# A change to a kernel

A Trainium2 kernel in Tile. Each change is traced through the code before it is run; then its result is given, and at the end why.

## The inputs

From the reference program:

~~~python
kernel_name = 'mk_conv_seq_d2_conv_nchw128_68a323'
~~~

The reference program's inputs, by name, type and shape:

~~~text
x: float32 [4, 128, 128, 128]
L0_conv_ln1_g: float32 [128]
L0_conv_ln1_b: float32 [128]
L0_conv_w_qkv: float32 [128, 384]
L0_conv_w_out: float32 [128, 128]
L0_conv_b_out: float32 [128]
L0_conv_ln2_g: float32 [128]
L0_conv_ln2_b: float32 [128]
L0_conv_w_p0: float32 [128, 256]
L0_conv_b_p0: float32 [256]
L0_conv_dw_k: float32 [256, 1, 5, 5]
L0_conv_bn_g: float32 [256]
L0_conv_bn_b: float32 [256]
L0_conv_w_p2: float32 [256, 128]
L0_conv_b_p2: float32 [128]
L1_conv_w1: float32 [128, 128, 3, 3]
L1_conv_w2: float32 [128, 128, 3, 3]
L1_conv_gamma1: float32 [128]
L1_conv_beta1: float32 [128]
L1_conv_gamma2: float32 [128]
L1_conv_beta2: float32 [128]
~~~

## The kernel

This version passes the check below. Parts that the changes do not touch are left out, as marked.

~~~python
from contextlib import ExitStack, nullcontext
import concourse.bass as bass
import concourse.tile as tile
from concourse import bass_isa, mybir
from concourse.masks import make_identity
from concourse._compat import with_exitstack
F32 = mybir.dt.float32
F8 = mybir.dt.float8e4
AF = mybir.ActivationFunctionType
ALU = mybir.AluOpType
AX = mybir.AxisListType
P = 128
HEADS = 4
HD = P // HEADS
RS = 16
STEP = RS - 2
NR = (P - RS) // STEP + 1
NT = RS * RS
RB = 4
LB = 8
NBLK = P // RB
NU2 = NBLK // 2
QW = P + 2
LN_EPS = 1e-5
BN_EPS = 1e-5
ROUND = 12582912.0
N_TAPS = 25
MAX_SCORE = 64.0
GR = 16
CW = P // 2
KD = 2 * (GR + 4)
NCK = 8
MANUAL = {mybir.EngineType.PE, mybir.EngineType.Activation, mybir.EngineType.DVE, mybir.EngineType.SP}
def row_chunks(start, stop, n=RB):
    return [(r, min(n, stop - r)) for r in range(start, stop, n)]
# ... lines 36 to 63 left out
):
    nc = tc.nc
    B = x.shape[0]
    PSUM = bass.MemoryType.PSUM
    tag = "s" if safe else "f"
    const = ctx.enter_context(tc.tile_pool(name=f"const_{tag}", bufs=1))
    dram = ctx.enter_context(
        tc.tile_pool(name=f"dram_{tag}", bufs=1, space=bass.MemoryType.DRAM)
    )
    xf_d = [dram.tile([P, P * P], F32, name=f"xf_d{b}") for b in range(B)]
    y2_d = [dram.tile([P + 4, 2, 2 * P, CW], F32, name=f"y2_d{b}") for b in range(B)]
    cv_d = [dram.tile([P // GR, 2 * P, GR * P], F32, name=f"cv_d{b}") for b in range(B)]
    dw_d = dram.tile([2 * NCK, KD, 3, 16 * 32], F32, name="dw_d")
    pad_d = dram.tile([2 * GR + 3, 7, 2 * P], F32, name="pad_d")
    band_d = dram.tile([32, 3, KD, 2 * P], F32, name="band_d")
    c1_d = [dram.tile([P, P * P], F32, name=f"c1_d{b}") for b in range(B - 1)]
    id_d = [dram.tile([P, P * P], F32, name=f"id_d{b}") for b in range(B)]
    def vector(v, name):
        n = v.shape[0] // P
        t = const.tile([P, n], F32, name=name)
        nc.sync.dma_start(out=t, in_=v.rearrange("(h p) -> p h", p=P))
        return t
    nc.scalar.preload_act_table_set("natural_log_exp_and_others")
    ident = const.tile([P, P], F32, name="ident")
    make_identity(nc, ident)
    ones = const.tile([P, HD], F32, name="ones")
    nc.vector.memset(ones, 1.0)
    eps_t = const.tile([P, 1], F32, name="eps_t")
    nc.vector.memset(eps_t, LN_EPS)
    mhalf = const.tile([P, 2], F32, name="mhalf")
    nc.vector.memset(mhalf, -0.5)
    wqkv = const.tile([P, 3 * P], F32, name="wqkv")
    nc.sync.dma_start(out=wqkv, in_=w_qkv)
    g1, b1 = vector(ln1_g, "g1"), vector(ln1_b, "b1")
    wo = const.tile([P, P], F32, name="wo")
# ... lines 99 to 101 left out
    wp0 = const.tile([P, 2, P], F32, name="wp0")
    nc.sync.dma_start(out=wp0, in_=w_p0.rearrange("p (h m) -> p h m", h=2))
    bp0 = vector(b_p0, "bp0")
    with (
        tc.tile_pool(name=f"prep_{tag}", bufs=1) as prep,
        tc.tile_pool(name=f"ps_p_{tag}", bufs=1, space=PSUM) as ps_p,
    ):
        center = prep.tile([P, P], F32, name="center")
        nc.vector.tensor_scalar(center, ident, -1.0 / P, None, ALU.add)
        nc.vector.tensor_scalar(wqkv[:, :P], wqkv[:, :P], float(HD) ** -0.5, None, ALU.mult)
        pb = ps_p.tile([P, 8], F32, name="pb")
        qb = const.tile([P, 1], F32, name="qb")
        nc.tensor.matmul(pb[:, 0:1], wqkv[:, :P], b1, start=True, stop=True)
        nc.vector.tensor_copy(qb, pb[:, 0:1])
        bv = prep.tile([P, 1], F32, name="bv")
# ... lines 117 to 120 left out
        for h in range(2):
            nc.tensor.matmul(pb[:, 3 + h : 4 + h], wp0[:, h, :], b2, start=True, stop=True)
        nc.vector.tensor_tensor(bp0, pb[:, 3:5], bp0, ALU.add)
        nc.vector.tensor_scalar(wqkv, wqkv, g1, None, ALU.mult)
        nc.vector.tensor_scalar(wp0, wp0, g2, None, ALU.mult)
        for w in (wqkv, wp0.rearrange("p h m -> p (h m)")):
            n = w.shape[1]
            pw = ps_p.tile([P, 3 * P], F32, name="pw")
            nc.tensor.matmul(pw[:, :n], center, w, start=True, stop=True)
            nc.vector.tensor_copy(w, pw[:, :n])
    quad = const.tile([P, HEADS], F32, name="quad")
    nc.vector.tensor_reduce(quad, ident.rearrange("p (q d) -> p q d", d=32), AX.X, ALU.add)
    bands = [(b, i) for b in range(B) for i in range(NR)]
    units = [(b, 0, P // GR) for b in range(B - 1)] + [(B - 1, g, n) for g, n in ((0, 4), (4, 2), (6, 2))]
    sctx = ctx.enter_context(ExitStack())
    st0 = sctx.enter_context(tc.tile_pool(name=f"st0_{tag}", bufs=1)).tile(
        [P, NCK, 2, 4, len(units), 6], F32, name="st0"
    )
    with ExitStack() as actx:
        pool = lambda name, bufs, **k: actx.enter_context(
            tc.tile_pool(name=f"{name}_{tag}", bufs=bufs, **k)
        )
        rp, op = pool("rp", 2), pool("op", 2)
        y2p, up, cp = pool("y2p", 1), pool("up", 3), pool("cp", 2)
        work, dev, xnp, xfp = pool("work", 1), pool("dev", 2), pool("xnp", 3), pool("xfp", 2)
        rowp = pool("rowp", 4, space=bass.MemoryType.DRAM)
        small = pool("small", 6)
        ps_s, ps_o, ps_m = (pool(n, k, space=PSUM) for n, k in (("ps_s", 1), ("ps_o", 1), ("ps_m", 3)))
        bctx = actx.enter_context(ExitStack())
        pool = lambda name, bufs: bctx.enter_context(tc.tile_pool(name=f"{name}_{tag}", bufs=bufs))
        xp, yp, sums = pool("xp", 2), pool("yp", 2), pool("sums", 1)
        att, attn_t, attn_v = pool("att", 2 if safe else 4), pool("attn_t", 2), pool("attn_v", 2)
        y2t = [[y2p.tile([P, RB, 2, CW], F32, name=f"y2_{h}{n}") for n in range(2)] for h in range(2)]
        stores = []
        xb, xr, yr, qs, kr, ob = {}, {}, {}, {}, {}, {}
        def scratch(n):
            return up.tile([P, 32 * CW], F32, name="u")[:, :n]
        def band_matrices():
            held = {}
            def zeros():
                zero = scratch(2 * 2 * 2 * CW)
                nc.gpsimd.memset(zero, 0.0)
                held["taps"] = taps = scratch(2 * P)[:N_TAPS]
                nc.sync.dma_start(out=taps, in_=dw_k.rearrange("c o i j -> (o i j) c"))
                n = (2 * GR + 3) * 7 * 2 * P // P
                nc.sync.dma_start(
                    out=pad_d.rearrange("y x c -> (y x c)").rearrange("(p n) -> p n", p=P),
                    in_=zero[:, :n],
                )
                held["zero"] = zero
            def edges(b):
                for d in (y2_d[b][0:2], y2_d[b][P + 2 :]):
                    nc.sync.dma_start(
                        out=d.rearrange("r e c x -> (r e c x)").rearrange("(p n) -> p n", p=P),
                        in_=held["zero"],
                    )
            def padded_taps():
                for dy in range(5):
                    nc.sync.dma_start(
                        out=pad_d[GR - 1 + dy, 1:6, :], in_=held["taps"][5 * dy : 5 * dy + 5, :]
                    )
            def by_outputs(ro):
                for eo in range(2):
                    nc.sync.dma_start(
                        out=band_d[2 * ro + eo].rearrange("s (r e) c -> s r (e c)", e=2),
                        in_=bass.AP(
                            pad_d.tensor,
                            pad_d[GR - 1 - ro, 1 - eo, 0:1].offset,
                            [[4 * P, 3], [7 * 2 * P, GR + 4], [1, 4 * P]],
                        ),
                    )
            def load(c, s):
                by_m = scratch(32 * 64)[:KD].rearrange("p (m c) -> p m c", m=32)
                nc.sync.dma_start(
                    out=by_m, in_=band_d[:, s, :, c : c + 64].rearrange("m p c -> p m c")
                )
                held[c, s] = by_m
            def turn(c, s, half):
                if half == 0:
                    held["c"] = scratch(32 * 64)[:KD]
# ... lines 201 to 211 left out
            def several(*steps):
                def run_all():
                    for s in steps:
                        s()
                return run_all
# ... lines 217 to 227 left out
        def quantised(n, w):
            q = const.tile([P, 9, P], F8, name=f"wq{n}")
            ks = const.tile([P, 1], F32, name=f"kscale{n}")
            wq.append(q)
            kscale.append(ks)
            held = {}
            def load():
                held["w"] = scratch(9 * P)
                nc.sync.dma_start(out=held["w"], in_=w)
            def largest():
                am = small.tile([P, 1], F32, name="am", bufs=2)
                nc.vector.tensor_reduce(am, held["w"], AX.X, ALU.max, apply_absolute_value=True)
                held["row"] = row = rowp.tile([4, 256], F32, name="row")
                store(row[0:1, :P].rearrange("a p -> p a"), am)
            def spread():
                row = held["row"]
                held["am"] = dev.tile([P, 256], F32, name="rstd")[:, :P]
                nc.sync.dma_start(out=held["am"], in_=bass.AP(row.tensor, row.offset, [[0, P], [1, P]]))
            def scales():
                alpha = held["alpha"] = small.tile([P, 1], F32, name="alpha", bufs=2)
                nc.vector.tensor_reduce(alpha, held["am"], AX.X, ALU.max)
                nc.vector.tensor_scalar(alpha, alpha, 1e-12, None, ALU.add)
                nc.vector.tensor_scalar(ks, alpha, 1.0 / 105.0, None, ALU.mult)
                held["ra"] = small.tile([P, 1], F32, name="ra", bufs=2)
                nc.vector.reciprocal(held["ra"], alpha)
            def clip():
                nc.vector.tensor_scalar(held["w"], held["w"], held["ra"], 1.0, ALU.mult, ALU.min)
            def widen():
                nc.vector.tensor_scalar(held["w"], held["w"], -1.0, 7.0, ALU.max, ALU.mult)
            def to_int():
                nc.vector.tensor_scalar(held["w"], held["w"], ROUND, None, ALU.add)
            def to_f8():
                nc.vector.tensor_scalar(
                    q.rearrange("p t o -> p (t o)"), held["w"], ROUND, None, ALU.subtract, saturate=False
                )
            def clip_all():
                scales()
                clip()
            return [load, largest, spread, clip_all, widen, to_int, to_f8]
        def normalise(src, n):
            held = {}
            w = n // 4
            def squares():
                held["sq"] = sq = work.tile([P, LB * P], F32, name="sq")
                nc.scalar.activation(sq[:, :n], src(), AF.Square)
            def variance():
                ps = ps_m.tile([P, 2, 256], F32, name="pm")
# ... lines 275 to 280 left out
                held["rstd"] = rstd = dev.tile([P, 256], F32, name="rstd")
# ... lines 282 to 287 left out
            def deviation():
                rstd = held.pop("rstd")[:, :w]
                nc.scalar.activation(rstd, rstd, AF.Ln, bias=eps_t)
                nc.scalar.activation(rstd, rstd, AF.Exp, scale=-0.5)
                held["row"] = row = rowp.tile([4, 256], F32, name="row")
                nc.scalar.dma_start(out=row[:, :w], in_=rstd[0:P:32, :])
            def spread():
                row = held.pop("row")
                held["xn"] = xn = xnp.tile([P, LB * P], F32, name="xn")
                nc.sync.dma_start(
                    out=xn[:, :n].rearrange("p (q w) -> p q w", q=4),
                    in_=bass.AP(row.tensor, row.offset, [[0, P], [256, 4], [1, w]]),
                )
            def scaled():
                xn = held.pop("xn")
                halves = [xn[:, hh * n // 2 : (hh + 1) * n // 2] for hh in range(2)]
                for hh, t in enumerate(halves):
                    nc.vector.tensor_tensor(t, t, src()[:, hh * n // 2 : (hh + 1) * n // 2], ALU.mult)
                return halves
            return squares, variance, deviation, spread, scaled
        def store(out, in_):
            stores.append((out, in_))
        def flush(n, engine=nc.sync):
            for out, in_ in stores[:n]:
                engine.dma_start(out=out, in_=in_)
            del stores[:n]
        def rows_of(t, r, n):
            return t[:, r : r + n, :].rearrange("p r c -> p (r c)")
        def windows(a, n):
            a = a[:, : n * P]
            return bass.AP(a.tensor, a.offset, [a.ap[0], [STEP, NR], [P, n], [1, RS]])
        def load_rows(pool, name, t, r, n):
            b, i = bands[t]
            xt = pool.tile([P, LB * P], F32, name=name)
            nc.sync.dma_start(
                out=xt[:, : n * P].rearrange("p (r c) -> p r c", c=P),
                in_=x[b, :, i * STEP + r : i * STEP + r + n, :],
            )
            return xt
        def row_blocks(t):
            return row_chunks(0 if bands[t][1] == 0 else 2, RS, LB)
        def load_ahead(t, n):
            if t + 1 < len(bands):
                nxt = row_blocks(t + 1)[n]
                xb[t + 1, nxt[0]] = load_rows(xp, "xt", t + 1, *nxt)
        def ln1_begin(t):
            b, i = bands[t]
            qs[t] = yp.tile([P, RS, P], F32, name="q")
            if i:
                nc.gpsimd.tensor_copy(rows_of(qs[t], 0, 2), rows_of(qs[t - 1], RS - 2, 2))
            for held, name in ((yr, "yr"), (kr, "kr")):
                held[t] = yp.tile([P, NR, RS, RS], F32, name=name)
                if i:
                    nc.gpsimd.tensor_copy(
                        held[t][:, :, 0:2, :], held[t - 1][:, :, RS - 2 :, :]
                    )
        def ln1_chunks(t):
            chunks = []
            for at, (r, n) in enumerate(row_blocks(t)):
                held = {}
                squares, variance, deviation, spread, scaled = normalise(lambda r=r, n=n: xb[t, r][:, : n * P], n * P)
                def second(r=r, n=n, at=at, held=held, scaled=scaled):
                    held["xn"] = scaled()
                    load_ahead(t, at)
                    for hh in range(2):
                        nc.gpsimd.tensor_copy(
                            yr[t][:, :, r + hh * n // 2 : r + (hh + 1) * n // 2, :],
                            windows(held["xn"][hh], n // 2),
                        )
                def project(m, hh, r=r, n=n // 2, held=held):
                    r = r + hh * n
                    pm = ps_m.tile([P, 512], F32, name="pm")
# ... lines 360 to 374 left out
        def post_begin(t):
            b, i = bands[t]
            rows = RS if i == NR - 1 else STEP
            o = ob[t]
            if i:
                nc.gpsimd.tensor_tensor(o[:, 0:2, :], o[:, 0:2, :], ob[t - 1][:, RS - 2 :, :], ALU.add)
                nc.gpsimd.tensor_scalar(o[:, 0:2, :], o[:, 0:2, :], 0.5, 1.0, ALU.mult, ALU.mult)
            seam = o[:, :rows, STEP : STEP * NR].rearrange("p r (j c) -> p r j c", c=STEP)[:, :, :, 0:2]
            nc.gpsimd.tensor_scalar(seam, seam, 0.5, 1.0, ALU.mult, ALU.mult)
        def finished(t):
            return row_chunks(0, RS if bands[t][1] == NR - 1 else STEP, LB)
        def fetch(t, n):
            xr[t, n] = load_rows(rp, "xr", t, *finished(t)[n])
        def post_chunks(t):
            b, i = bands[t]
            chunks = []
            for at, (r, n) in enumerate(finished(t)):
# ... lines 392 to 395 left out
                def project(hh, r=r, n=n, at=at, held=held):
                    if hh == 0:
                        held["xf"] = xfp.tile([P, LB * P], F32, name="xf")
                    px = slice(hh * n // 2 * P, (hh + 1) * n // 2 * P)
                    pm = ps_m.tile([P, 512], F32, name="pm")
# ... lines 401 to 410 left out
                def second(held=held, scaled=scaled):
                    held["xn"] = scaled()
                def p0(h, hh, r=r, n=n // 2, held=held):
                    row = i * STEP + r + hh * n
                    pm = ps_m.tile([P, 512], F32, name="pm")
# ... lines 416 to 420 left out
                    nc.scalar.activation(
                        y[:, :n],
                        pm[:, : n * P].rearrange("p (r c e) -> p r e c", r=n, e=2),
                        AF.Identity, bias=bp0[:, h : h + 1],
                    )
                    store(
                        y2_d[b][row + 2 : row + n + 2, :, h * P : (h + 1) * P, :].rearrange(
                            "r e p x -> p (r e) x"
                        ),
# ... lines 430 to 435 left out
            return chunks
        def weights(wt, k, jj, n, dma):
            for half in range(2):
                dma(
                    out=wt[64 * half : 64 * half + KD].rearrange("p s c m -> p s (c m)"),
                    in_=dw_d[2 * k + half, :, :, 256 * jj : 256 * (jj + n)],
                )
        def conv_steps(n, ahead=2, rest=None):
            b, g0, ng = units[n]
            nc_ = min(8, 32 // ng)
            tiles = [(k, jj, c) for k in range(NCK) for jj in range(2) for c in range(0, 8, nc_)]
            steps, U, W = [], {}, {}
            nj = nc_ // 4
            def load(at):
                k, jj, c = tiles[at]
                if rest:
                    W[k, jj] = rest[0][k][:, :, 8 * jj : 8 * jj + 8, :]
                    ut = rest[1].tile([P, ng * nc_ * CW], F32, name="u")
                else:
                    if c == 0:
                        W[k, jj] = up.tile([P, 3, 8, 32], F32, name="w")
                        weights(W[k, jj], k, jj, 1, nc.sync.dma_start)
                    ut = up.tile([P, 32 * CW], F32, name="u")[:, : ng * nc_ * CW]
                U[at] = ut = ut.rearrange("p (g c x) -> p g c x", g=ng, c=nc_)
                for half in range(2):
                    ch = 32 * k + 16 * half + 8 * jj + c
                    for a, z in ((0, GR), (GR, GR + 4)):
                        nc.sync.dma_start(
                            out=ut[64 * half + 2 * a : 64 * half + 2 * z].rearrange(
                                "p g c x -> p g (c x)"
                            ),
                            in_=bass.AP(
                                y2_d[b].tensor,
                                y2_d[b][GR * g0 + a, 0, ch, 0:1].offset,
                                [[2 * P * CW, 2 * (z - a)], [GR * 2 * 2 * P * CW, ng], [1, nc_ * CW]],
                            ),
                        )
            def products(at):
                k, jj, c0 = tiles[at]
                ut, wt = U.pop(at), W[k, jj]
                if rest:
                    sc = ps_s.tile([P, 2, 2, NT], F32, name=f"sc{at % 2}")
                    pc = [
                        sc[:, half].rearrange("p a n -> p (a n)")[:, : nj * ng * CW].rearrange(
                            "p (j g x) -> p j g x", j=nj, g=ng
                        )
                        for half in range(2)
                    ]
                else:
                    pc = [ps_m.tile([P, nj, ng, CW], F32, name="pm") for _ in range(2)]
                for j in range(nj):
                    for s, (a, z) in ((1, (0, CW)), (0, (1, CW)), (2, (0, CW - 1))):
                        for half in range(2):
                            hs = slice(64 * half, 64 * half + KD)
                            for q in range(4):
                                c = 4 * j + q
                                nc.tensor.matmul(
                                    pc[half][32 * q : 32 * q + 32, j, :, a:z],
                                    wt[hs, s, c0 + c, :], ut[hs, :, c, a + s - 1 : z + s - 1],
                                    start=(s == 1), stop=(s == 2),
                                )
                for half in range(2):
                    cv = (rest[1] if rest else cp).tile([P, nj, ng, CW], F32, name=f"c{half}")
                    nc.scalar.copy(
                        cv.rearrange("p j g x -> p (j g x)"), pc[half].rearrange("p j g x -> p (j g x)")
                    )
                    for j in range(nj):
                        nc.vector.bn_stats(
                            st0[:, k, half, 2 * jj + c0 // 4 + j, n, :], cv[:, j].rearrange("p g x -> p (g x)")
                        )
                        ch = 32 * k + 16 * half + 8 * jj + c0 + 4 * j
                        store(
                            bass.AP(
                                cv_d[b].tensor,
                                cv_d[b][g0, ch, 0:1].offset,
                                [[CW, P], [2 * P * GR * P, ng], [1, CW]],
                            ),
                            cv[:, j],
                        )
            def begin():
                for at in range(ahead):
                    load(at)
            steps.append(begin)
            for at in range(len(tiles)):
                def one(at=at):
                    if at + ahead < len(tiles):
                        load(at + ahead)
                    products(at)
                steps.append(one)
            return steps
        def attention(t):
            b, i = bands[t]
            S = {}
            def begin():
                ob[t] = op.tile([P, RS, P], F32, name="ob")
            def queries(j, hs, r=0, n=RS):
                return qs[t][hs, r : r + n, j * STEP : j * STEP + RS]
            def region(src, j):
                return src[t][:, j].rearrange("p r c -> p (r c)")
            def values_in(j):
                two = range(j, min(j + 2, NR))
                pv = ps_m.tile([P, 2, 2, P], F32, name="pm")
                for m in range(len(two)):
                    for c in range(2):
                        nc.tensor.matmul(
                            pv[:, m, c, :], region(yr, j + m)[:, c * P : (c + 1) * P], wqkv[:, 2 * P :],
                            start=True, stop=True,
                        )
                v = attn_v.tile([P, 2, 2, P], F32, name="v")
                nc.scalar.copy(v[:, : len(two)], pv[:, : len(two)])
                for m in range(len(two)):
                    S["v", j + m] = v[:, m]
            def scores(j):
                sc = [ps_s.tile([P, 2, 2, NT], F32, name=f"sc{p}") for p in range(2)]
# ... lines 550 to 558 left out
                for p in range(2):
                    pt = att.tile([P, 2, 2, NT], F32, name="pt")
                    nc.scalar.activation(pt, sc[p], AF.Exp)
                    S["pt", j].append(pt)
            def halves(j):
                S["sm", j] = []
                for p in range(2):
                    sm = sums.tile([P, 2, NT], F32, name=f"sm{p}")
                    pt = S["pt", j][p]
                    add = nc.vector.tensor_tensor if p else nc.gpsimd.tensor_tensor
                    add(sm, pt[:, :, 0, :], pt[:, :, 1, :], ALU.add)
                    S["sm", j].append(sm)
            def scores_safe(j):
                S["pt", j] = [att.tile([P, 2, 2, NT], F32, name="pt") for p in range(2)]
                qt = attn_t.tile([P, NT], F32, name="rd")
# ... lines 574 to 576 left out
                for h in range(HEADS):
                    hs = slice(h * HD, (h + 1) * HD)
                    sc = ps_s.tile([P, 2, 2, NT], F32, name=f"sc{h % 2}")
# ... lines 580 to 585 left out
                    nmax = small.tile([P, 2], F32, name="nmax")
                    nc.vector.tensor_reduce(nmax, sc[:, 0], AX.X, ALU.max, negate=True)
                    pr = attn_t.tile([P, 2, NT], F32, name="pr")
                    den = small.tile([P, 2], F32, name="den")
# ... lines 590 to 605 left out
            def values(j):
                pt, v = S.pop(("pt", j)), S.pop(("v", j))
                po = ps_o.tile([P, 2, NT], F32, name="po")
                for kc in range(2):
                    for h in range(HEADS):
                        hs = slice(h * HD, (h + 1) * HD)
                        nc.tensor.matmul(
                            po[hs, 0, :], v[:, kc, hs], pt[h // 2][:, h % 2, kc, :],
                            start=(kc == 0), stop=(kc == 1),
                        )
                if not safe:
                    sm = S.pop(("sm", j))
                    for h in range(HEADS):
                        hs = slice(h * HD, (h + 1) * HD)
                        nc.tensor.matmul(
                            po[hs, 1, :], ones, sm[h // 2][:, h % 2, :], start=True, stop=True
                        )
                o, po_ = ob[t], po[:, 0, :].rearrange("p (r c) -> p r c", c=RS)
                new = o[:, :, j * STEP + 2 if j else 0 : j * STEP + RS]
                part = attn_t.tile([P, RS, 2], F32, name="part")
                if safe:
                    nc.vector.tensor_copy(new, po_[:, :, 2 if j else 0 :])
                    if j:
                        nc.vector.tensor_copy(part, po_[:, :, 0:2])
                else:
                    rd = sums.tile([P, NT], F32, name="rd")
                    nc.vector.reciprocal(rd, po[:, 1, :])
                    rd_ = rd.rearrange("p (r c) -> p r c", c=RS)
                    nc.vector.tensor_tensor(new, po_[:, :, 2 if j else 0 :], rd_[:, :, 2 if j else 0 :], ALU.mult)
                    if j:
                        nc.vector.tensor_tensor(part, po_[:, :, 0:2], rd_[:, :, 0:2], ALU.mult)
                if j:
                    seam = o[:, :, j * STEP : j * STEP + 2]
                    nc.gpsimd.tensor_tensor(seam, seam, part, ALU.add)
# ... lines 640 to 643 left out
        def beside(t):
            one = list(early) if t else ln1_chunks(1)
            early[:] = ln1_chunks(t + 2) if t + 2 < T else []
            two = post_chunks(t - 1) if t else []
            had = len(todo)
            if t >= 2:
                b, i = bands[t - 2]
                if i == NR - 1 and b < B - 1:
                    todo.extend(conv_steps(b))
                    share[0] = NR if b < B - 2 else 5
                elif b == B - 1 and i == 4:
                    todo.extend(conv_steps(B - 1))
                    share[0] = 2
                elif b == B - 1 and i == 6:
                    todo.extend(conv_steps(B))
                    share[0] = 1
            fresh = len(todo) > had
            n = len(todo) // share[0] if fresh else -(-len(todo) // max(share[0], 1))
            conv = [todo.pop(0) for _ in range(n)]
            share[0] -= 1
            a1, a2 = one if one else ([None] * 9,) * 2
            b1, b2 = two if two else ([None] * 11,) * 2
            if t == T:
                return [
                    *conv, *left, *b1[:2], *b2[:2], b1[2], b1[3], b2[2], b2[3], b1[4], b2[4], b1[5], b2[5],
                    b1[6], *b1[7:], b2[6], *b2[7:],
                ]
            c = [[] for _ in range(NR)]
            d = [[] for _ in range(NR)]
            twice = len(conv) > NR
            for j in sorted((1, 3, 5, 7, 8, 4, 6, 2, 0)[: len(conv)]):
                c[j] = [conv.pop(0)]
                d[j] = [conv.pop(0)] if twice and j and conv else []
            x1 = lambda: fetch(t, 0)
            x2 = lambda: fetch(t, 1)
            f, left[:] = list(left), b2[7:]
            s1 = early[0][0] if early else None
            plan = [
                ([a1[1]], [], f, [*c[0], a1[2]]),
                ([], [a1[3], *c[1]], [], [a2[0]]),
                ([a2[1]], [a1[4]], b1[:2], [*c[2], a2[2]]),
                ([], [a2[3], *c[3]], [], [b1[2]]),
                ([b1[3]], [a2[4]], [*a1[5:], *b2[:2]], [*c[4], b1[4]]),
                ([], [b1[5], *c[5]], [], [b2[2]]),
                ([b2[3]], [b1[6]], a2[5:], [*c[6], b2[4]]),
                ([], [b2[5], x1, *c[7]], [], []),
                ([], [b2[6], x2], b1[7:], [*c[8], s1]),
            ]
            if t == 0:
                plan[0] = ([], [], [], [*c[0], *a1[:3]])
            if t <= NR:
                left[:] = [*b1[9:], *b2[7:]]
                full = (f[:3], f[3:], b1[:2], a1[5:7], a1[7:], b2[:2], a2[5:7], a2[7:], b1[7:9])
                plan = [(one, two, w, four) for (one, two, three, four), w in zip(plan, full)]
            return [(one, two, three, four + d[j]) for j, (one, two, three, four) in enumerate(plan)]
        def run(steps):
            for s in steps:
                if s:
                    n = len(stores)
                    s()
                    flush(n)
        T = len(bands)
        todo, share, left, early = [], [0], [], []
        wq, kscale, tail = [], [], []
        one, two = quantised(0, w1), quantised(1, w2)
        for n in range(len(one) + 1):
            todo += one[n : n + 1] + two[max(n - 1, 0) : n]
        todo += band_matrices()
        share[0] = NR + 1
        for blk in row_blocks(0):
            xb[0, blk[0]] = load_rows(xp, "xt", 0, *blk)
        bng, bnb = vector(bn_g, "bng"), vector(bn_b, "bnb")
        wp2 = const.tile([P, 2, P], F32, name="wp2")
        nc.sync.dma_start(out=wp2, in_=w_p2.rearrange("(h p) m -> p h m", p=P))
        bp2 = vector(b_p2, "bp2")
        ga1, be1 = vector(gamma1, "ga1"), vector(beta1, "be1")
        ga2, be2 = vector(gamma2, "ga2"), vector(beta2, "be2")
        with nullcontext() if safe else tc.manual_schedule(engines=MANUAL):
            ln1_begin(0)
            for steps in zip(*ln1_chunks(0)):
                run(steps)
            last = None
            for t in range(T):
                flush(len(stores))
                scores, halves, values_in, values = attention(t)
                if t + 1 < T:
                    ln1_begin(t + 1)
                for j, side in enumerate(beside(t)):
                    scores(j)
                    if last:
                        last()
                    run(side[0])
                    halves(j)
                    if j == 0 and t:
                        post_begin(t - 1)
                    run(side[1])
                    if j % 2 == 0:
                        values_in(j)
                    run(side[2])
                    run(side[3])
                    last = lambda j=j, values=values: values(j)
            last()
            post_begin(T - 1)
            flush(len(stores))
            bctx.close()
            tail += [actx.enter_context(tc.tile_pool(name=f"late{n}_{tag}", bufs=n)) for n in (1, 4)]
            all_w = [tail[0].tile([P, 3, 16, 32], F32, name=f"w{k}") for k in range(NCK)]
            for k in range(NCK // 2):
                weights(all_w[k], k, 0, 2, nc.sync.dma_start)
            run(beside(T))
            flush(len(stores))
            run(todo)
            for n, s in enumerate(conv_steps(len(units) - 1, 4, (all_w, tail[1]))):
                s()
                flush(len(stores), nc.scalar)
                if n < NCK // 2:
                    weights(all_w[NCK // 2 + n], NCK // 2 + n, 0, 2, nc.sync.dma_start)
            flush(len(stores))
    def affine(mean, var, n, gamma, beta, name):
        rs = const.tile([P, n], F32, name=f"rs{name}")
        nc.vector.tensor_scalar(rs, var, BN_EPS, None, ALU.add)
        nc.gpsimd.tensor_tensor(rs, rs, mhalf[:, :n], ALU.pow)
        scale = const.tile([P, n], F32, name=f"scale{name}")
        nc.vector.tensor_tensor(scale, rs, gamma, ALU.mult)
        shift = const.tile([P, n], F32, name=f"shift{name}")
        nc.vector.tensor_tensor(shift, mean, scale, ALU.mult)
        nc.vector.tensor_tensor(shift, beta, shift, ALU.subtract)
        return scale, shift
    def batchnorm(st, gamma, beta, ks, times, name):
        mv = const.tile([P, 2], F32, name=f"mv{name}")
        ks2 = const.tile([P, 1], F32, name=f"ks2{name}")
        gk = const.tile([P, 2], F32, name=f"gk{name}")
        bt = const.tile([P, 1], F32, name=f"bt{name}")
        at = B * NBLK - 8
        def before():
            nc.vector.tensor_tensor(ks2, ks, ks, ALU.mult)
            for n, sign in enumerate((1.0, -1.0)):
                nc.vector.tensor_scalar(gk[:, n : n + 1], gamma, ks, sign * times, ALU.mult, ALU.mult)
            nc.vector.tensor_scalar(bt, beta, times, None, ALU.mult)
        def most():
            nc.vector.bn_aggr(mv, st[:, :at, :].rearrange("p c s -> p (c s)"))
            half = at * RB * P / 2.0
            for n in range(2):
                e = st[:, at - 1, 3 * n : 3 * n + 3]
                nc.vector.memset(e[:, 0:1], half)
                nc.vector.tensor_copy(e[:, 1:2], mv[:, 0:1])
                nc.vector.tensor_scalar(e[:, 2:3], mv[:, 1:2], half, None, ALU.mult)
        def rest():
            nc.vector.bn_aggr(mv, st[:, at - 1 :, :].rearrange("p c s -> p (c s)"))
            rs = const.tile([P, 1], F32, name=f"rs{name}")
            nc.vector.tensor_scalar(rs, mv[:, 1:2], ks2, BN_EPS, ALU.mult, ALU.add)
            nc.gpsimd.tensor_tensor(rs, rs, mhalf[:, :1], ALU.pow)
            scale = const.tile([P, 2], F32, name=f"scale{name}")
            nc.vector.tensor_scalar(scale, gk, rs, None, ALU.mult)
            shift = const.tile([P, 1], F32, name=f"shift{name}")
            nc.vector.scalar_tensor_tensor(
                shift, mv[:, 0:1], scale[:, 1:2], bt, ALU.mult, ALU.add
            )
            return scale[:, 0:1], shift
        return before, most, rest
    mv0 = const.tile([P, 2, 2], F32, name="mv0")
    with (
        tc.tile_pool(name=f"bn0_{tag}", bufs=1) as bn0,
        tc.tile_pool(name=f"ps_q_{tag}", bufs=1, space=PSUM) as ps_q,
    ):
        nk = NCK * 2 * 4
        mv = bn0.tile([P, 2, nk], F32, name="mvp")
# ... lines 811 to 813 left out
        sq = bn0.tile([P, nk], F32, name="sqp")
        nc.vector.tensor_tensor(sq, mv[:, 0, :], mv[:, 0, :], ALU.mult)
        nc.vector.tensor_tensor(mv[:, 1, :], mv[:, 1, :], sq, ALU.add)
        all1 = bn0.tile([P, 1], F32, name="all1")
        nc.vector.memset(all1, 1.0 / 32)
        pq = ps_q.tile([P, 2, 2], F32, name="pq")
        for m in range(2):
            ex = bn0.tile([P, nk, 4], F32, name=f"ex{m}")
# ... lines 822 to 830 left out
        sq0 = bn0.tile([P, 2], F32, name="sq0")
# ... lines 832 to 835 left out
    if not safe:
        with (
            tc.tile_pool(name="prep2", bufs=1) as prep,
            tc.tile_pool(name="ps_p2", bufs=1, space=PSUM) as ps_p,
        ):
            sq = prep.tile([P, 2 * P], F32, name="sq")
            nc.vector.tensor_tensor(sq, wqkv[:, : 2 * P], wqkv[:, : 2 * P], ALU.mult)
            all1 = prep.tile([P, P], F32, name="all1")
            nc.vector.memset(all1, 1.0)
            pn = ps_p.tile([P, 2 * P], F32, name="pn")
            nc.tensor.matmul(pn, all1, sq, start=True, stop=True)
            norm = prep.tile([P, 2 * HEADS], F32, name="norm")
# ... lines 848 to 850 left out
            mask = prep.tile([P, HEADS], F32, name="mask")
# ... lines 852 to 854 left out
            qb2 = prep.tile([P, 1], F32, name="qb2")
            nc.vector.tensor_tensor(qb2, qb, qb, ALU.mult)
            nc.vector.tensor_scalar(mask, mask, qb2, None, ALU.mult)
            pq = ps_p.tile([P, HEADS], F32, name="pq")
            nc.tensor.matmul(pq, all1, mask, start=True, stop=True)
            bound = prep.tile([P, HEADS], F32, name="bound")
# ... lines 861 to 863 left out
            top = prep.tile([P, 1], F32, name="top")
# ... lines 865 to 868 left out
    st1 = const.tile([P, B * NBLK, 6], F32, name="st1")
    st2 = const.tile([P, B * NBLK, 6], F32, name="st2")
    q1p = ctx.enter_context(tc.tile_pool(name="q1p", bufs=1))
    def padded(pool, name):
        q = pool.tile([P, QW, QW], F8, name=name)
        nc.gpsimd.memset(q[:, 0, :], 0.0)
        nc.gpsimd.memset(q[:, QW - 1, :], 0.0)
        nc.gpsimd.memset(q[:, 1 : QW - 1, 0:1], 0.0)
        nc.gpsimd.memset(q[:, 1 : QW - 1, QW - 1 :], 0.0)
        return q
    U = 2 * RB * P
    units = [(b, k) for b in range(B) for k in range(NU2)]
    def pixels(k):
        return slice(k * U, (k + 1) * U)
    def rows_in(q, k):
        return q[:, 1 + 2 * RB * k : 1 + 2 * RB * (k + 1), 1 : 1 + P]
    def conv3x3(pool, n, w):
        b, k = units[n]
        pc = pool.tile([P, 2, RB, P], F32, name="pc")
        for h in range(2):
            r = (2 * k + h) * RB
            for t in range(9):
                dy, dx = divmod(t, 3)
                nc.tensor.matmul(
                    pc[:, h], w[:, t, :], q1[b][:, r + dy : r + dy + RB, dx : dx + P],
                    start=(t == 0), stop=(t == 8),
                )
        return pc.rearrange("p h r c -> p h (r c)")
    def stats_of(st, n, pc):
        for h in range(2):
            nc.vector.bn_stats(st[:, 2 * n + h, :], pc[:, h])
    def to_int(q, a):
        nc.vector.tensor_scalar(
            q, a.rearrange("p (r c) -> p r c", c=P), ROUND, None, ALU.subtract, saturate=False
        )
    c1_s = q1p.tile([P, P * P], F32, name="c1_s")
# ... lines 905 to 907 left out
    def gelu_stage():
        with (
            tc.tile_pool(name="ld", bufs=3) as ld,
            tc.tile_pool(name="bw", bufs=2) as bw,
            tc.tile_pool(name="ps_b", bufs=2, space=PSUM) as ps_b,
            tc.tile_pool(name="ps_c", bufs=2, space=PSUM) as ps_c,
        ):
            loaded, stores = {}, []
            def load(n):
                b, k = units[n]
                cv = ld.tile([P, 2, U], F32, name="cv")
                nc.sync.dma_start(
                    out=cv,
                    in_=cv_d[b][k // 2].rearrange("(h p) n -> p h n", p=P)[:, :, pixels(k % 2)],
                )
                xf = ld.tile([P, U], F32, name="xfl")
                nc.sync.dma_start(out=xf, in_=xf_d[b][:, pixels(k)])
                loaded[n] = cv, xf
            def gelus(n):
                cv = loaded[n][0]
                for h in range(2):
                    nc.scalar.activation(
                        cv[:, h], cv[:, h], AF.Gelu, bias=sh0[:, h : h + 1], scale=sc0[:, h : h + 1]
                    )
                nc.scalar.activation(cv, cv, AF.Gelu)
            def second_projection(n):
                b, k = units[n]
                cv, xf = loaded.pop(n)
                pb = ps_b.tile([P, 2, RB * P], F32, name="pb")
# ... lines 937 to 942 left out
                y = bw.tile([P, U], F32, name="y")
# ... lines 944 to 949 left out
                a = bw.tile([P, U], F32, name="a")
# ... lines 951 to 953 left out
            def quantise(n, a):
                b, k = units[n]
                nc.vector.tensor_scalar(a, a, 15.0, ROUND, ALU.mult, ALU.add)
                to_int(rows_in(q1[b], k), a)
            def keep(n, pc):
                b, k = units[n]
                c = c1_s[:, pixels(k)] if b == B - 1 else bw.tile([P, U], F32, name="c1")
                nc.scalar.copy(c, pc.rearrange("p h n -> p (h n)"))
                if b < B - 1:
                    stores.append((c1_d[b][:, pixels(k)], c))
# ... lines 964 to 988 left out
    def last_stages():
        with (
            tc.tile_pool(name="fp", bufs=3) as fp,
            tc.tile_pool(name="zp", bufs=4) as zp,
            tc.tile_pool(name="idp", bufs=8) as idp,
            tc.tile_pool(name="ps_d", bufs=4, space=PSUM) as ps_d,
        ):
# ... lines 996 to 1000 left out
            def load_first(n):
                b, k = units[n]
                if b == B - 1:
                    firsts[n] = c1_s[:, pixels(k)]
                else:
                    firsts[n] = fp.tile([P, U], F32, name="c1l")
                    nc.sync.dma_start(out=firsts[n], in_=c1_d[b][:, pixels(k)])
            def load_id(at):
                b, k = units[order[at]]
                idt[at] = idp.tile([P, U], F32, name="idt")
                nc.sync.dma_start(out=idt[at], in_=id_d[b][:, pixels(k)])
# ... lines 1012 to 1035 left out
            for at, n in enumerate(order):
                b, k = units[n]
                pc = conv3x3(ps_d, n, wq[1]).rearrange("p h n -> p (h n)") if b < B - 1 else c1_s[:, pixels(k)]
                z = zp.tile([P, U], F32, name="z")
# ... lines 1040 to 1049 left out
def conv_seq_kernel(tc: tile.TileContext, *args: bass.AP):
    nc = tc.nc
    with tc.tile_pool(name="flag", bufs=1) as fp:
        flag = fp.tile([1, 1], mybir.dt.int32, name="flag")
        layers(tc, False, flag, *args)
        large = nc.values_load(flag[0:1, 0:1])
        with tc.If(large > 0):
            layers(tc, True, flag, *args)
_INS = [
# ... lines 1059 to 1063 left out
def kernel(**inputs):
# ... lines 1065 to 1071 left out
    for name in _INS:
# ... lines 1073 to 1078 left out
        args.append(nc.dram_tensor(f"in_{name}_dram", a.shape, _mybir.dt.from_np(a.dtype), kind="ExternalInput").ap())
    args.append(nc.dram_tensor("out_0_dram", tuple(inputs["x"].shape), _mybir.dt.float32, kind="ExternalOutput").ap())
# ... lines 1081 to 1085 left out
~~~

## The check

Each version is built for the chip and then run in the instruction-level simulator with its race detector on. The run must end, and the outputs must be finite and agree with the reference within bounds. A version can fail by a data race, a semaphore race, a deadlock, NaN or inf, wrong values, a read of memory that it has not written, or a refusal by the build. The simulator fills memory that was never written with NaN and refuses most reads of bytes that still belong to an earlier tile. Tile gives a tile its slot at its first write; tiles of one tag take their slots in the order in which the code first writes them, while other ready work may be reordered; a deadlock over slots is found when the kernel is built.

## Change 1, to the kernel above

~~~diff
--- before.py
+++ after.py
@@ -141,7 +141,7 @@
             tc.tile_pool(name=f"{name}_{tag}", bufs=bufs, **k)
         )
         rp, op = pool("rp", 2), pool("op", 2)
-        y2p, up, cp = pool("y2p", 1), pool("up", 3), pool("cp", 2)
+        y2p = pool("y2p", 1)
         work, dev, xnp, xfp = pool("work", 1), pool("dev", 2), pool("xnp", 3), pool("xfp", 2)
         rowp = pool("rowp", 4, space=bass.MemoryType.DRAM)
         small = pool("small", 6)
@@ -149,6 +149,7 @@
         bctx = actx.enter_context(ExitStack())
         pool = lambda name, bufs: bctx.enter_context(tc.tile_pool(name=f"{name}_{tag}", bufs=bufs))
         xp, yp, sums = pool("xp", 2), pool("yp", 2), pool("sums", 1)
+        up, cp = pool("up", 3), pool("cp", 2)
         att, attn_t, attn_v = pool("att", 2 if safe else 4), pool("attn_t", 2), pool("attn_v", 2)
         y2t = [[y2p.tile([P, RB, 2, CW], F32, name=f"y2_{h}{n}") for n in range(2)] for h in range(2)]
         stores = []
@@ -440,7 +441,25 @@
                     out=wt[64 * half : 64 * half + KD].rearrange("p s c m -> p s (c m)"),
                     in_=dw_d[2 * k + half, :, :, 256 * jj : 256 * (jj + n)],
                 )
-        def conv_steps(n, ahead=2, rest=None):
+        def depthwise(outs, wt, ut, n):
+            for j in range(n // 4):
+                for s, (a, z) in ((1, (0, CW)), (0, (1, CW)), (2, (0, CW - 1))):
+                    for half in range(2):
+                        hs = slice(64 * half, 64 * half + KD)
+                        for q in range(4):
+                            c = 4 * j + q
+                            nc.tensor.matmul(
+                                outs[half][32 * q : 32 * q + 32, j, :, a:z],
+                                wt[hs, s, c, :], ut[hs, :, c, a + s - 1 : z + s - 1],
+                                start=(s == 1), stop=(s == 2),
+                            )
+        def input_of(b, g, ng, ch, n, a, z):
+            return bass.AP(
+                y2_d[b].tensor,
+                y2_d[b][GR * g + a, 0, ch, 0:1].offset,
+                [[2 * P * CW, 2 * (z - a)], [GR * 2 * 2 * P * CW, ng], [1, n * CW]],
+            )
+        def conv_steps(n, ahead=2):
             b, g0, ng = units[n]
             nc_ = min(8, 32 // ng)
             tiles = [(k, jj, c) for k in range(NCK) for jj in range(2) for c in range(0, 8, nc_)]
@@ -448,14 +467,10 @@
             nj = nc_ // 4
             def load(at):
                 k, jj, c = tiles[at]
-                if rest:
-                    W[k, jj] = rest[0][k][:, :, 8 * jj : 8 * jj + 8, :]
-                    ut = rest[1].tile([P, ng * nc_ * CW], F32, name="u")
-                else:
-                    if c == 0:
-                        W[k, jj] = up.tile([P, 3, 8, 32], F32, name="w")
-                        weights(W[k, jj], k, jj, 1, nc.sync.dma_start)
-                    ut = up.tile([P, 32 * CW], F32, name="u")[:, : ng * nc_ * CW]
+                if c == 0:
+                    W[k, jj] = up.tile([P, 3, 8, 32], F32, name="w")
+                    weights(W[k, jj], k, jj, 1, nc.sync.dma_start)
+                ut = up.tile([P, 32 * CW], F32, name="u")[:, : ng * nc_ * CW]
                 U[at] = ut = ut.rearrange("p (g c x) -> p g c x", g=ng, c=nc_)
                 for half in range(2):
                     ch = 32 * k + 16 * half + 8 * jj + c
@@ -464,38 +479,15 @@
                             out=ut[64 * half + 2 * a : 64 * half + 2 * z].rearrange(
                                 "p g c x -> p g (c x)"
                             ),
-                            in_=bass.AP(
-                                y2_d[b].tensor,
-                                y2_d[b][GR * g0 + a, 0, ch, 0:1].offset,
-                                [[2 * P * CW, 2 * (z - a)], [GR * 2 * 2 * P * CW, ng], [1, nc_ * CW]],
-                            ),
+                            in_=input_of(b, g0, ng, ch, nc_, a, z),
                         )
             def products(at):
                 k, jj, c0 = tiles[at]
                 ut, wt = U.pop(at), W[k, jj]
-                if rest:
-                    sc = ps_s.tile([P, 2, 2, NT], F32, name=f"sc{at % 2}")
-                    pc = [
-                        sc[:, half].rearrange("p a n -> p (a n)")[:, : nj * ng * CW].rearrange(
-                            "p (j g x) -> p j g x", j=nj, g=ng
-                        )
-                        for half in range(2)
-                    ]
-                else:
-                    pc = [ps_m.tile([P, nj, ng, CW], F32, name="pm") for _ in range(2)]
-                for j in range(nj):
-                    for s, (a, z) in ((1, (0, CW)), (0, (1, CW)), (2, (0, CW - 1))):
-                        for half in range(2):
-                            hs = slice(64 * half, 64 * half + KD)
-                            for q in range(4):
-                                c = 4 * j + q
-                                nc.tensor.matmul(
-                                    pc[half][32 * q : 32 * q + 32, j, :, a:z],
-                                    wt[hs, s, c0 + c, :], ut[hs, :, c, a + s - 1 : z + s - 1],
-                                    start=(s == 1), stop=(s == 2),
-                                )
+                pc = [ps_m.tile([P, nj, ng, CW], F32, name="pm") for _ in range(2)]
+                depthwise(pc, wt[:, :, c0:], ut, nc_)
                 for half in range(2):
-                    cv = (rest[1] if rest else cp).tile([P, nj, ng, CW], F32, name=f"c{half}")
+                    cv = cp.tile([P, nj, ng, CW], F32, name=f"c{half}")
                     nc.scalar.copy(
                         cv.rearrange("p j g x -> p (j g x)"), pc[half].rearrange("p j g x -> p (j g x)")
                     )
@@ -523,6 +515,66 @@
                     products(at)
                 steps.append(one)
             return steps
+        def conv_rest(n, w_t, u_t, c_t):
+            b, g0, ng = units[n]
+            early = 5
+            at = GR + 2
+            def load(k, a, z, g, m):
+                for half in range(2):
+                    ch = 32 * k + 16 * half
+                    nc.sync.dma_start(
+                        out=U[k][64 * half + 2 * a : 64 * half + 2 * z, g : g + m].rearrange(
+                            "p g c x -> p g (c x)"
+                        ),
+                        in_=input_of(b, g0 + g, m, ch, 16, a, z),
+                    )
+            U = [u_t.tile([P, ng, 16, CW], F32, name=f"u{k}") for k in range(NCK)]
+            W = [w_t.tile([P, 3, 16, 32], F32, name=f"w{k}") for k in range(NCK)]
+            for k in range(NCK):
+                weights(W[k], k, 0, 2, nc.gpsimd.dma_start)
+            for k in range(early):
+                load(k, 0, at, 0, 1)
+            def late(k):
+                if k < early:
+                    load(k, 0, at, 1, 1)
+                    load(k, at, GR + 4, 0, ng)
+                else:
+                    load(k, 0, GR, 0, ng)
+                    load(k, GR, GR + 4, 0, ng)
+            def step(k):
+                sc = ps_s.tile([P, 2, 2, NT], F32, name=f"sc{k % 2}")
+                pc = [
+                    sc[:, half].rearrange("p a n -> p (a n)").rearrange("p (j g x) -> p j g x", j=4, g=ng)
+                    for half in range(2)
+                ]
+                depthwise(pc, W[k], U[k], 16)
+                for half in range(2):
+                    cv = c_t.tile([P, 4, ng, CW], F32, name=f"c{half}")
+                    nc.scalar.copy(
+                        cv.rearrange("p j g x -> p (j g x)"), pc[half].rearrange("p j g x -> p (j g x)")
+                    )
+                    for j in range(4):
+                        nc.vector.bn_stats(
+                            st0[:, k, half, j, n, :], cv[:, j].rearrange("p g x -> p (g x)")
+                        )
+                    engine = (nc.sync, nc.scalar)[half]
+                    for g in range(ng):
+                        engine.dma_start(
+                            out=bass.AP(
+                                cv_d[b].tensor,
+                                cv_d[b][g0 + g, 32 * k + 16 * half, 0:1].offset,
+                                [[CW, P], [4 * GR * P, 4], [1, CW]],
+                            ),
+                            in_=cv[:, :, g],
+                        )
+            def run_all():
+                for k in range(4):
+                    late(k)
+                for k in range(NCK):
+                    step(k)
+                    if k + 4 < NCK:
+                        late(k + 4)
+            return run_all
         def attention(t):
             b, i = bands[t]
             S = {}
@@ -704,7 +756,7 @@
                     flush(n)
         T = len(bands)
         todo, share, left, early = [], [0], [], []
-        wq, kscale, tail = [], [], []
+        wq, kscale = [], []
         one, two = quantised(0, w1), quantised(1, w2)
         for n in range(len(one) + 1):
             todo += one[n : n + 1] + two[max(n - 1, 0) : n]
@@ -743,22 +795,18 @@
                     run(side[3])
                     last = lambda j=j, values=values: values(j)
             last()
+            assert not todo
+            flush(len(stores))
             post_begin(T - 1)
+            bctx.close()
+            pools = [actx.enter_context(tc.tile_pool(name=f"late{n}_{tag}", bufs=n)) for n in (1, 2)]
+            run(left)
+            left.clear()
             flush(len(stores))
-            bctx.close()
-            tail += [actx.enter_context(tc.tile_pool(name=f"late{n}_{tag}", bufs=n)) for n in (1, 4)]
-            all_w = [tail[0].tile([P, 3, 16, 32], F32, name=f"w{k}") for k in range(NCK)]
-            for k in range(NCK // 2):
-                weights(all_w[k], k, 0, 2, nc.sync.dma_start)
+            rest = conv_rest(len(units) - 1, pools[0], pools[0], pools[1])
             run(beside(T))
             flush(len(stores))
-            run(todo)
-            for n, s in enumerate(conv_steps(len(units) - 1, 4, (all_w, tail[1]))):
-                s()
-                flush(len(stores), nc.scalar)
-                if n < NCK // 2:
-                    weights(all_w[NCK // 2 + n], NCK // 2 + n, 0, 2, nc.sync.dma_start)
-            flush(len(stores))
+            rest()
     def affine(mean, var, n, gamma, beta, name):
         rs = const.tile([P, n], F32, name=f"rs{name}")
         nc.vector.tensor_scalar(rs, var, BN_EPS, None, ALU.add)
~~~

### Trace

1. The diff, hunk by hunk.
 - `up`, `cp` move from `actx` into `bctx`, between `sums` and `att`.
 - New `depthwise` and `input_of`; `conv_steps` loses `rest` and calls them (tags `w`, `u`, `c0`, `c1`, `pm`).
 - New `conv_rest`: eight `u{k}`, eight `w{k}`, PSUM `sc0`/`sc1`, `c0`/`c1`, reads of `y2_d` and `dw_d`, writes to `st0` and `cv_d`, and weight DMAs on `nc.gpsimd`.
 - `tail` goes. The end of the main loop gets `assert not todo`, an earlier flush, pools `late1` and `late2`, `run(left)` before `conv_rest`, and `rest()` last.

2. Lifetime of `up` and `cp`. Question: does anything use them after `bctx.close()`? Users are `scratch` (`band_matrices`, `quantised`) and `conv_steps`, all reached through `todo`. Take B = 2, T = 18. The first list starts with share 10, drained by ceiling division, so t = 9 takes the remainder. At t = 10, `bands[8]` is (0, 8): unit 0 has ng 8, nc_ 4, 32 tiles, 33 steps, share 5, taken as 6, 7, 7, 7, 6 through t = 14. At t = 15, `bands[13]` is (1, 4): 17 steps with share 2 give 8 and then 9. At t = 17, `bands[15]` is (1, 6): 17 steps, share 1, all taken. There `c` places nine and `d` eight, since `twice and j` excludes j = 0; 17 are placed. `todo` is empty, so the assertion holds and the old `run(todo)` had nothing to run. For larger B, images before the last two spread 33 steps over nine bands and end before the next extension. At `beside(T)`, `bands[T-2]` has i = 7, which matches no branch, and n is 0. No late user exists.

3. Space. The bytes per partition inside `bctx`, not safe: `xt` 8192; `q` 16384; `yr` and `kr` 2 × 18432; `sm0`, `sm1`, `rd` 5120; `u` 24576 and `w` 9216; `c0`, `c1` 8192; `pt` 16384; `part` 256; `v` 4096. The sum is 129280, the same total as before, only regrouped. The late pools: u 8 × 8192 = 65536, w 8 × 6144 = 49152, c 2 × 2 × 2048 = 8192, sum 122880. That is 6400 below what the first layer already fits over the same base. For the safe pass the base gains only `nmax` and `den`, a few hundred bytes. It fits.

4. `run(left)` moved. At t = 17, `left` holds `b2[7:]` of band T-2, whose `second` (`b2[6]`) runs in the plan at j = 8. The steps are `p0`, using `pm`, `bp0`, `y2t` and `held["xn"]` from `xnp`, all outside `bctx`; some lines of `post_chunks` are left out, but these steps already ran after `bctx.close()`. `left.clear()` stops `*left` in `beside(T)` from repeating them. Then `flush(len(stores))` issues what is still pending of their stores. `post_begin(T - 1)` adds no store.

5. Early reads of `y2_d`. Question: are the rows there yet? The last unit is (B-1, 6, 2). `load(k, 0, at, 0, 1)` with `at = GR + 2` reads rows 96 to 113. Band 7 finishes image rows 98 to 111, stored at `row + 2`, so up to 113. The range ends exactly on the last row flushed in step 4, and Tile orders the DRAM read after those writes. Rows 114 and up, written in `beside(T)`, are read only by `late`: group 7 with a 0 to 18 is rows 112 to 129, and a 18 to 20 is rows 114, 115, 130, 131. `late` is traced after `run(beside(T))` and its flush. `y2_d` has 132 rows, so row 131 is in bounds; 130 and 131 are the edge rows written by `edges`.

6. Coverage of `U[k]`. Shape [128, 2, 16, 64]. For k < 5: partitions 0 to 35 of group 0, then of group 1, then 36 to 39 of both. For k from 5: 0 to 31 and 32 to 39 of both groups. The same at offset 64. Matmuls read `hs = slice(64 * half, 64 * half + KD)`, 40 partitions, all written. For m = 1 the shapes are [36, 1, 1024] on both sides; strides 2·P·CW per half row and GR·4·P·CW per group match the `y2_d` layout. Channels 32k + 16·half through +15 are contiguous, CW apart.

7. `W[k]`: `weights(W[k], k, 0, 2, nc.gpsimd.dma_start)` takes columns 0 to 512 of `dw_d`, [40, 3, 512] each side. No transpose, so it is legal on that queue. These DMAs depend on release of the old `bctx` bytes and on the writers of `dw_d`, partly left out; Tile tracks both.

8. `depthwise` from `conv_steps`: `wt[:, :, c0:]` then `wt[hs, s, c, :]` is the former `c0 + c`; `n // 4` is nj. The nesting is unchanged.

9. PSUM in `step`. `sc` is [128, 2, 2, 256], two banks; `sc[:, half]` is 512 floats, exactly 4 × 2 × 64, one bank. Does a later `start=True` spoil an earlier group? The Trainium skill (PSUM) says the first matmul of a group clears bits, not data, in its bank and the quadrants it writes. For j = 0 all of s = 1, 0, 2 finish in issue order before j = 1 starts in that bank, so only closed groups lose bits. The four q are different quadrants. Half 0 and half 1 are different row tiles, and that page wants those kept out of one bank: `sc[:, half]` gives each its own bank.

10. Statistics and stores. `st0[:, k, half, j, n, :]`: the old index `2 * jj + c0 // 4 + j` counted channels by four, as j does now over 16. `cv[:, j]` holds 128 values as before. The store starts at `[g0 + g, 32 * k + 16 * half]` with `[[CW, P], [4 * GR * P, 4], [1, CW]]`: 128 × 64 floats are four channels of 2048, and j steps four channels. `cv[:, :, g]` is [128, 4, 64], matching. All 16 channels of both groups are written.

11. Can the in-order queues lock up? SP holds late(0..3), then the half 0 stores of step 0, late(4), stores of step 1, late(5), and so on. Step 4 needs late(4), queued behind step 0 stores, which need only U[0] and W[0]. Step 7 needs late(7), behind step 3. `sc0` at step 2 waits for step 0's copies; `c0` at step 2 waits for step 0's stores, already queued. On the scalar queue the half 1 stores follow their own copy, so no wait points forward. Early U loads stand before the SP work of `beside(T)`, but wait only for earlier work: the users of `bctx` bytes, such as the last `values`, the last conv and Pool's work, and the stores of `y2_d` rows 96 to 113. Each `u{k}`, `w{k}` has its own tag, so U[5] being first written after step 1 does not disturb slot order.

12. The removed `tail` code took only its own tile waits with it; Tile derives the new ones from the tiles. The local `early` in `conv_rest` shadows the outer list only there, and the value 5 agrees with both branches of `late`.

13. Weighing. No step leads to a failure. The riskiest access is the early load of rows 96 to 113, closed by `run(left)` and `flush(len(stores))` ahead of `conv_rest`. Remaining risk lies in unprinted lines and in slot scheduling of the unforced Pool queue. The forecast is that the version passes.

Verdict before the run: it passes the check (chance of passing: 87 in 100).

### Result

The version passed the check. It also gave the right result on a Trainium2 chip.

## Why change 1 passed

A near version produced NaN or inf:

~~~text
NonfiniteError: y2_d3_71 has 12288 nan elements, 33.33333333333333%
~~~

From that version to this one:

~~~diff
--- before.py
+++ after.py
@@ -801,4 +801,7 @@
             bctx.close()
             pools = [actx.enter_context(tc.tile_pool(name=f"late{n}_{tag}", bufs=n)) for n in (1, 2)]
+            run(left)
+            left.clear()
+            flush(len(stores))
             rest = conv_rest(len(units) - 1, pools[0], pools[0], pools[1])
             run(beside(T))
~~~

`conv_rest` moves part of the last unit's input loads ahead of `run(beside(T))`. `load(k, 0, at, 0, 1)` with `at = GR + 2` reads `y2_d` rows 96 to 113. The second chunk of band T-2 covers image rows 106 to 111, stored at rows 108 to 113. Its projections sit in `left`, because the plan sets `left[:] = b2[7:]`. In the old code they ran inside `beside(T)`, before any read of those rows.

Here `run(left)` and `flush(len(stores))` issue those stores ahead of `conv_rest`, so Tile sees writes before the read. `left.clear()` keeps `beside(T)` from repeating them. The flush is needed because `run` leaves the last step's stores pending.

The near version lacks these three lines. Its message reports 12288 NaN, one third of 36864. The early load has 36 × 1 × 1024 = 36864 elements, and six unwritten rows of two half rows give 12 × 1024 = 12288. The message names the tensor, not the instruction, but the counts fit this load. `y2_d3` also fits the last image if B is 4 (inferred).

The deciding rule comes from the code and the check: memory never written holds NaN, and Tile orders a read only after writes already traced.

The trace in hindsight. Step 5 decided it: the early rows 96 to 113 end on the last row that `left` stores, and step 4 found the moved `run(left)` with its flush. The message's counts confirm that pairing. Step 2 took B = 2 as an example; its counts recompute, and with B = 4 the 33-step and 17-step lists also empty before the assertion. The pass settles the space sum and the slot order for this build, and step 11's doubt about queues locking up. Steps 4 and 7 rested partly on left-out lines of `post_chunks` and the writers of `dw_d`.

To carry over. When a load from a DRAM scratch tensor is moved earlier, list the rows it reads and find which deferred steps and queued stores write them. Those must be issued before the load, since Tile cannot order a read after a write that is traced later.
